# A change to a kernel

A Trainium2 kernel in Tile. Each change is traced through the code before it is run; then its result is given, and at the end why.

## The inputs

From the reference program:

~~~python
kernel_name = 'mk_flamingo_gated_d2_seqx_r8_79eb75'
~~~

The reference program's inputs, by name, type and shape:

~~~text
x: float32 [16, 128, 256]
ctx_2048: float32 [16, 128, 256]
g_xattn: float32 [2]
g_ffn: float32 [2]
L0_xattn_ssm_kernel: float32 [16, 256]
L0_xattn_D: float32 [16]
L0_ffn_w12: float32 [8, 256, 256]
L0_ffn_w3: float32 [8, 256, 128]
L0_ffn_router_w: float32 [8, 256]
L0_ffn_expert_bias: float32 [8]
L0_ffn_sw1: float32 [1024, 256]
L0_ffn_sw2: float32 [1024, 256]
L0_ffn_sw3: float32 [256, 1024]
L1_ffn_Wr: float32 [32, 256]
L1_ffn_br: float32 [32]
L1_ffn_W1: float32 [32, 128, 256]
L1_ffn_W2: float32 [32, 256, 128]
L1_ffn_Ws1: float32 [256, 256]
L1_ffn_Ws2: float32 [256, 256]
~~~

## The kernel

This version passes the check below.

~~~python
from contextlib import ExitStack
import numpy as np
import concourse.bass as bass
import concourse.tile as tile
from concourse import mybir
from concourse._compat import with_exitstack
from concourse.masks import make_causal_mask, make_identity
F32 = mybir.dt.float32
I32 = mybir.dt.int32
U32 = mybir.dt.uint32
AF = mybir.ActivationFunctionType
ALU = mybir.AluOpType
AX = mybir.AxisListType
P = 128
B = 16
D = 256
KC = D // P
EPS = 1e-5
NEG = -3.0e38
CH = 4
NCHUNK = B // CH
TOK = CH * P
SSM_H, SSM_I = 16, 8
HALF = B // 2
E0, SH0 = 8, 8
E1, SH1, TOPK1, G1 = 32, 2, 6, 8
NE1 = E1 + SH1
SPLIT1 = 16
NH, HD = 16, 16
@with_exitstack
def flamingo(ctx: ExitStack, tc: tile.TileContext, a: dict, out: bass.AP):
    nc = tc.nc
    V, S, G, T = nc.vector, nc.scalar, nc.gpsimd, nc.tensor
    base = ctx.enter_context(tc.tile_pool(name="base", bufs=1))
    wpool = ctx.enter_context(tc.tile_pool(name="weights", bufs=1))
    small = ctx.enter_context(tc.tile_pool(name="small", bufs=3))
    psum = ctx.enter_context(tc.tile_pool(name="psum", bufs=2, space=bass.MemoryType.PSUM))
    def bank(tag, name, bufs):
        return psum.tile([P, 512], F32, tag=tag, name=name, bufs=bufs)
    xs = [base.tile([P, D], F32, tag=f"x{b}", name=f"x{b}") for b in range(B)]
    cs = [base.tile([P, D], F32, tag=f"c{b}", name=f"c{b}") for b in range(B)]
    cT = [base.tile([P, KC, HALF, P], F32, tag=f"cT{i}", name=f"cT{i}") for i in range(2)]
    def row(name, n):
        t = base.tile([P, n], F32, tag=name, name=name)
        nc.scalar.dma_start(out=t, in_=bass.AP(tensor=a[name].tensor, offset=0, ap=[[0, P], [1, n]]))
        return t
    tg_x, tg_f = row("g_xattn", 2), row("g_ffn", 2)
    d_row = row("L0_xattn_D", SSM_H)
    bias0 = row("L0_ffn_expert_bias", E0)
    br1 = row("L1_ffn_br", E1)
    rw0 = base.tile([P, KC, E0], F32, tag="rw0", name="rw0")
    nc.scalar.dma_start(out=rw0, in_=a["rw0"])
    rw1 = base.tile([P, KC, E1], F32, tag="rw1", name="rw1")
    nc.scalar.dma_start(out=rw1, in_=a["rw1"])
    def load_half(i):
        for b in range(i * HALF, (i + 1) * HALF):
            nc.sync.dma_start(out=xs[b], in_=a["x"][b])
        for kc in range(KC):
            nc.sync.dma_start(out=cT[i][:, kc], in_=a["ctxT"][kc, :, i * HALF : (i + 1) * HALF, :])
    ident = base.tile([P, P], F32, tag="ident", name="ident")
    make_identity(nc, ident)
    causal = base.tile([P, P], F32, tag="causal", name="causal")
    make_causal_mask(nc, causal, mask_val=NEG)
    io_i = base.tile([P, E1], I32, tag="io_i", name="io_i")
    G.iota(io_i, pattern=[[1, E1]], base=0, channel_multiplier=0)
    io_f = base.tile([P, E1], F32, tag="io_f", name="io_f")
    V.tensor_copy(io_f, io_i)
    pick = base.tile([P, 2], F32, tag="pick", name="pick")
    V.tensor_reduce(pick, ident.rearrange("p (r m d) -> p m r d", m=2, d=HD), AX.XY, ALU.add)
    S.activation(tg_x, tg_x, AF.Tanh)
    S.activation(tg_f, tg_f, AF.Tanh)
    def norm_T(pool, tiles, dst, label):
        n = len(tiles)
        st = small.tile([P, n, 6], F32, tag="st", name=f"st_{label}")
        mv = small.tile([P, n, 2], F32, tag="mv", name=f"mv_{label}")
        rs = small.tile([P, n], F32, tag="rs", name=f"rs_{label}")
        for i, b in enumerate(tiles):
            V.bn_stats(out=st[:, i, :], in_=xs[b])
            V.bn_aggr(out=mv[:, i, :], in_=st[:, i, :])
        V.tensor_scalar_add(rs, mv[:, :, 1], EPS)
        S.activation(rs, rs, AF.Sqrt)
        V.reciprocal(rs, rs)
        for i in range(0, n, 2):
            tp = bank("tr", f"tp_{label}_{i}", 2)
            for k in range(2):
                xn = pool.tile([P, D], F32, tag="xn", name=f"xn_{label}_{i + k}", bufs=3)
                V.tensor_scalar(
                    xn, xs[tiles[i + k]], mv[:, i + k, 0:1], rs[:, i + k : i + k + 1], ALU.subtract, ALU.mult
                )
                for kc in range(KC):
                    at = (k * KC + kc) * P
                    T.transpose(tp[:, at : at + P], xn[:, kc * P : (kc + 1) * P], ident)
            S.copy(dst(i // 2), tp.rearrange("p (k c t) -> p k c t", k=2, c=KC))
    with tc.tile_pool(name="conv", bufs=2) as cv:
        toe = [cv.tile([P, 4, D], F32, tag=f"toe{i}", name=f"toe{i}", bufs=1) for i in range(SSM_H // 4)]
        load_half(0)
        han = []
        for i in range(SSM_H // 2):
            u = cv.tile([P, 2, D], F32, tag="han", name=f"han{i}")
            nc.sync.dma_start(
                out=u,
                in_=bass.AP(tensor=a["ssm_rev"].tensor, offset=i * 2 * (P + D), ap=[[1, P], [P + D, 2], [1, D]]),
            )
            han.append(u)
        load_half(1)
        wB = wpool.tile([P, KC, 2, SH0 * P], F32, tag="wB", name="sw12")
        nc.sync.dma_start(out=wB[:, :, 0], in_=a["sw1"])
        nc.sync.dma_start(out=wB[:, :, 1], in_=a["sw2"])
        wC = wpool.tile([P, SH0 + E0, D], F32, tag="wC", name="sw3w3")
        nc.sync.dma_start(out=wC[:, :SH0], in_=a["sw3"])
        nc.sync.dma_start(out=wC[:, SH0:], in_=a["w3"])
        wA = wpool.tile([P, KC, E0, D], F32, tag="wA", name="w12")
        nc.sync.dma_start(out=wA, in_=a["w12"])
        for b in range(B):
            nc.sync.dma_start(out=cs[b], in_=a["ctx"][b])
        eye2 = cv.tile([P, D], F32, tag="eye2", name="eye2", bufs=1)
        V.memset(eye2, 0.0)
        V.tensor_copy(eye2[:, :P], ident)
        for h in range(SSM_H):
            V.scalar_tensor_tensor(
                toe[h // 4][:, h % 4, :], eye2, d_row[:, h : h + 1], han[h // 2][:, h % 2, ::-1], ALU.mult, ALU.add
            )
        def prepare(i):
            qT = cv.tile([P, KC, HALF, P], F32, tag="qT", name=f"qT{i}")
            norm_T(
                cv,
                list(range(i * HALF, (i + 1) * HALF)),
                lambda j: qT[:, :, 2 * j : 2 * j + 2, :].rearrange("p c k t -> p k c t"),
                f"conv{i}",
            )
            return qT
        def convolve(i, qT):
            oT = cv.tile([P, KC, HALF, P], F32, tag="oT", name=f"oT{i}")
            n = HALF * SSM_I
            for h in range(SSM_H):
                hs = slice(h * SSM_I, (h + 1) * SSM_I)
                kv = cv.tile([P, KC, HALF, SSM_I, SSM_I], F32, tag="kv", name=f"kv{i}_{h}", bufs=2)
                full = [P, HALF, SSM_I, SSM_I]
                for kc in range(KC):
                    c = cT[i][:, kc, :, hs]
                    G.tensor_tensor(
                        kv[:, kc], c.unsqueeze(3).to_broadcast(full), c.unsqueeze(2).to_broadcast(full), ALU.mult
                    )
                t = toe[h // 4][:, h % 4]
                for lb in range(KC):
                    y = bank("mm", f"y{i}_{h}_{lb}", 4)
                    for kc in range(lb + 1):
                        off = (lb - kc) * P
                        T.matmul(
                            y,
                            lhsT=t[:, off : off + P],
                            rhs=kv[:, kc].rearrange("p b i j -> p (b i j)"),
                            start=(kc == 0),
                            stop=(kc == lb),
                        )
                    pr = cv.tile([P, n, SSM_I], F32, tag="pr", name=f"pr{i}_{h}_{lb}", bufs=3)
                    V.tensor_tensor(
                        pr.rearrange("p (b j) i -> p b j i", b=HALF),
                        y.rearrange("p (b i j) -> p b j i", b=HALF, i=SSM_I),
                        qT[:, lb, :, hs].unsqueeze(2).to_broadcast(full),
                        ALU.mult,
                    )
                    V.tensor_reduce(
                        oT[:, lb, :, hs], pr.rearrange("p (b j) i -> p b j i", b=HALF), AX.X, ALU.add
                    )
            for j in range(HALF):
                b = i * HALF + j
                tp = bank("tr", f"to{b}", 2)
                for lb in range(KC):
                    T.transpose(tp[:, lb * P : (lb + 1) * P], oT[:, lb, j, :], ident)
                V.scalar_tensor_tensor(xs[b], tp[:, :D], tg_x[:, 0:1], xs[b], ALU.mult, ALU.add)
        qTs = [prepare(i) for i in range(2)]
        for i in range(2):
            convolve(i, qTs[i])
    work = ctx.enter_context(tc.tile_pool(name="work", bufs=2))
    def chunk_T(c, label):
        xT = work.tile([P, KC, TOK], F32, tag="xT", name=f"xT_{label}{c}")
        norm_T(
            work,
            list(range(c * CH, (c + 1) * CH)),
            lambda j: xT[:, :, 2 * j * P : 2 * (j + 1) * P].rearrange("p c (k t) -> p k c t", k=2),
            f"{label}{c}",
        )
        return xT
    def router(xT, rw, ne, label):
        lg = bank("tr", f"lg_{label}", 2)
        for t in range(CH):
            for kc in range(KC):
                T.matmul(
                    lg[:, t * ne : (t + 1) * ne],
                    lhsT=xT[:, kc, t * P : (t + 1) * P],
                    rhs=rw[:, kc, :],
                    start=(kc == 0),
                    stop=(kc == KC - 1),
                )
        return lg[:, : CH * ne].rearrange("p (t e) -> p t e", t=CH)
    def top_mask(score, n, k, label):
        m8 = small.tile([P, CH, 8], F32, tag="m8", name=f"m8_{label}")
        i8 = small.tile([P, CH, 8], U32, tag="i8", name=f"i8_{label}")
        for t in range(CH):
            V.max(m8[:, t, :], score[:, t, :])
            V.max_index(i8[:, t, :], m8[:, t, :], score[:, t, :])
        f8 = small.tile([P, CH, 8], F32, tag="f8", name=f"f8_{label}")
        V.tensor_copy(f8, i8)
        eq = small.tile([P, CH, k, n], F32, tag=f"eq{n}_{k}", name=f"eq_{label}", bufs=1)
        mask = small.tile([P, CH, n], F32, tag=f"mask{n}", name=f"mask_{label}")
        V.tensor_tensor(
            eq,
            io_f[:, :n].unsqueeze(1).unsqueeze(1).to_broadcast([P, CH, k, n]),
            f8[:, :, :k].unsqueeze(3).to_broadcast([P, CH, k, n]),
            ALU.is_equal,
        )
        V.tensor_reduce(mask, eq.rearrange("p t k n -> p t n k"), AX.X, ALU.add)
        return mask
    def normalised(s, mask, ne, tiny, scale, tg, label):
        w = small.tile([P, CH, ne], F32, tag=f"w{ne}", name=f"w_{label}")
        V.tensor_tensor(w, s, mask, ALU.mult)
        den = small.tile([P, CH], F32, tag="den", name=f"den_{label}")
        V.tensor_reduce(den, w, AX.X, ALU.add)
        V.tensor_scalar_add(den, den, tiny)
        V.reciprocal(den, den)
        V.tensor_scalar(den, den, scale, tg, ALU.mult, ALU.mult)
        gate = small.tile([P, CH, ne], F32, tag=f"gate{ne}", name=f"gate_{label}", bufs=2)
        V.tensor_tensor(gate, w, den.unsqueeze(2).to_broadcast([P, CH, ne]), ALU.mult)
        return gate
    def route0(xT, c):
        lg = router(xT, rw0, E0, f"r0_{c}")
        s = small.tile([P, CH, E0], F32, tag="s0", name=f"s0_{c}")
        S.activation(s, lg, AF.Sigmoid)
        sel = small.tile([P, CH, E0], F32, tag="sel0", name=f"sel0_{c}")
        V.tensor_tensor(sel, s, bias0.unsqueeze(1).to_broadcast([P, CH, E0]), ALU.add)
        mask = top_mask(sel, E0, 2, f"e0_{c}")
        return normalised(s, mask, E0, 1e-9, 1.0, tg_f[:, 0:1], f"r0_{c}")
    def route1(xT, c):
        lg = router(xT, rw1, E1, f"r1_{c}")
        s = small.tile([P, CH, E1], F32, tag="s1", name=f"s1_{c}")
        V.tensor_tensor(s, lg, br1.unsqueeze(1).to_broadcast([P, CH, E1]), ALU.add)
        S.activation(s, s, AF.Sigmoid)
        v = s.rearrange("p t (g q) -> p (t g) q", q=4)
        hi = small.tile([P, CH * G1, 2], F32, tag="hi", name=f"hi_{c}")
        lo = small.tile([P, CH * G1, 2], F32, tag="lo", name=f"lo_{c}")
        V.tensor_tensor(hi, v[:, :, 0:2], v[:, :, 2:4], ALU.max)
        V.tensor_tensor(lo, v[:, :, 0:2], v[:, :, 2:4], ALU.min)
        m1 = small.tile([P, CH * G1], F32, tag="m1", name=f"m1_{c}")
        m2 = small.tile([P, CH * G1], F32, tag="m2", name=f"m2_{c}")
        m3 = small.tile([P, CH * G1], F32, tag="m3", name=f"m3_{c}")
        V.tensor_tensor(m1, hi[:, :, 0], hi[:, :, 1], ALU.max)
        V.tensor_tensor(m2, hi[:, :, 0], hi[:, :, 1], ALU.min)
        V.tensor_tensor(m3, lo[:, :, 0], lo[:, :, 1], ALU.max)
        V.tensor_tensor(m2, m2, m3, ALU.max)
        gw = small.tile([P, CH, G1], F32, tag="gw", name=f"gw_{c}")
        V.tensor_tensor(gw.rearrange("p t g -> p (t g)"), m1, m2, ALU.add)
        gmask = top_mask(gw, G1, 4, f"g1_{c}")
        ms = small.tile([P, CH, E1], F32, tag="ms", name=f"ms_{c}")
        V.tensor_tensor(
            ms.rearrange("p t (g q) -> p (t g) q", q=4),
            v,
            gmask.rearrange("p t g -> p (t g)").unsqueeze(2).to_broadcast([P, CH * G1, 4]),
            ALU.mult,
        )
        mask = top_mask(ms, E1, TOPK1, f"e1_{c}")
        return normalised(s, mask, E1, 1e-20, 2.5, tg_f[:, 1:2], f"r1_{c}")
    def up(w, xT, name):
        ps = bank("mm", name, 4)
        for kc in range(KC):
            T.matmul(ps, lhsT=w(kc), rhs=xT[:, kc, :], start=(kc == 0), stop=(kc == KC - 1))
        return ps
    def down(hids, ws, gate, c, label):
        for t0 in range(0, CH, 2):
            o = bank("o", f"o_{label}_{t0}", 2)
            for k in range(2):
                for j, (h, w) in enumerate(zip(hids, ws)):
                    T.matmul(
                        o[:, k * D : (k + 1) * D],
                        lhsT=h[:, (t0 + k) * P : (t0 + k + 1) * P],
                        rhs=w,
                        start=(j == 0),
                        stop=(j == len(hids) - 1),
                    )
            for k in range(2):
                xb = xs[c * CH + t0 + k]
                V.scalar_tensor_tensor(xb, o[:, k * D : (k + 1) * D], gate(t0 + k), xb, ALU.mult, ALU.add)
    def glu(w1, w2, xT, h, label):
        p1 = up(w1, xT, f"pg_{label}")
        p2 = up(w2, xT, f"pu_{label}")
        s = work.tile([P, TOK], F32, tag="act", name=f"silu_{label}", bufs=3)
        S.activation(s, p1, AF.Silu)
        V.tensor_tensor(h, s, p2, ALU.mult)
    def ffn0(c, xT, gate):
        shared = []
        for j in range(SH0):
            if j % 4 == 0:
                big = work.tile([P, 4, TOK], F32, tag="big", name=f"hs{c}_{j}", bufs=4)
            cols = slice(j * P, (j + 1) * P)
            shared.append(big[:, j % 4, :])
            glu(lambda kc: wB[:, kc, 0, cols], lambda kc: wB[:, kc, 1, cols], xT, shared[j], f"s{c}_{j}")
        pending = lambda: down(
            shared, [wC[:, j, :] for j in range(SH0)], lambda t: tg_f[:, 0:1], c, f"s{c}"
        )
        for e in range(E0):
            h = work.tile([P, TOK], F32, tag="h", name=f"he{c}_{e}", bufs=3)
            glu(lambda kc: wA[:, kc, e, :P], lambda kc: wA[:, kc, e, P:], xT, h, f"e{c}_{e}")
            pending()
            pending = lambda h=h, e=e: down(
                [h], [wC[:, SH0 + e, :]], lambda t: gate[:, t, e : e + 1], c, f"e{c}_{e}"
            )
        pending()
    xT = chunk_T(0, "f0")
    gate = route0(xT, 0)
    for c in range(NCHUNK):
        now = xT, gate
        if c + 1 < NCHUNK:
            xT = chunk_T(c + 1, "f0")
            gate = route0(xT, c + 1)
        ffn0(c, *now)
    n2 = NE1 - SPLIT1
    w1b = wpool.tile([P, KC, SPLIT1, P], F32, tag="wB", name="W1a")
    w2a = wpool.tile([P, SPLIT1, D], F32, tag="wD", name="W2a")
    w1a = wpool.tile([P, KC, n2, P], F32, tag="wA", name="W1b")
    w2b = wpool.tile([P, n2, D], F32, tag="wC", name="W2b")
    nc.sync.dma_start(out=w1b, in_=a["W1"][:, :, :SPLIT1, :])
    nc.sync.dma_start(out=w2a, in_=a["W2"][:, :SPLIT1, :])
    nc.sync.dma_start(out=w1a[:, :, : E1 - SPLIT1], in_=a["W1"][:, :, SPLIT1:, :])
    nc.sync.dma_start(out=w1a[:, :, E1 - SPLIT1 :], in_=a["Ws1"])
    nc.sync.dma_start(out=w2b[:, : E1 - SPLIT1], in_=a["W2"][:, SPLIT1:, :])
    nc.sync.dma_start(out=w2b[:, E1 - SPLIT1 :], in_=a["Ws2"])
    def scores(b, xT):
        kz = work.tile([P, KC, 2, P], F32, tag="kz", name=f"kz{b}")
        for m in range(2):
            V.tensor_scalar_mul(kz[:, :, m, :], cT[b // HALF][:, :, b % HALF, :], pick[:, m : m + 1])
        ex = work.tile([P, NH, P], F32, tag="big", name=f"ex{b}", bufs=4)
        cols = slice((b % CH) * P, (b % CH + 1) * P)
        for r in range(4):
            sc = bank("mm", f"sc{b}_{r}", 4)
            rows = slice(32 * r, 32 * (r + 1))
            for kc in range(KC):
                T.matmul(
                    sc[:, kc * D : (kc + 1) * D],
                    lhsT=xT[rows, kc, cols],
                    rhs=kz[rows, kc].rearrange("p m t -> p (m t)"),
                    start=True,
                    stop=True,
                )
            V.tensor_tensor(
                ex[:, 4 * r : 4 * r + 4, :],
                sc.rearrange("p (h t) -> p h t", t=P),
                causal.unsqueeze(1).to_broadcast([P, 4, P]),
                ALU.add,
            )
        mx = small.tile([P, NH], F32, tag="mx", name=f"mx{b}")
        V.tensor_reduce(mx, ex, AX.X, ALU.max)
        scale = HD**-0.5
        V.tensor_scalar_mul(mx, mx, -scale)
        den = small.tile([P, NH], F32, tag="aden", name=f"aden{b}")
        for i in range(NH):
            S.activation(
                ex[:, i, :], ex[:, i, :], AF.Exp, bias=mx[:, i : i + 1], scale=scale, accum_out=den[:, i : i + 1]
            )
        rd = small.tile([P, NH], F32, tag="rd", name=f"rd{b}")
        V.reciprocal(
            rd.rearrange("p (c r m) -> p r c m", c=KC, m=2), den.rearrange("p (r c m) -> p r c m", c=KC, m=2)
        )
        V.tensor_scalar_mul(rd, rd, tg_x[:, 1:2])
        return ex, rd
    def values(b, ex, rd):
        pT = work.tile([P, NH, P], F32, tag="big", name=f"pT{b}", bufs=4)
        for r in range(4):
            tp = bank("tr", f"pt{b}_{r}", 2)
            for i in range(4):
                T.transpose(tp[:, i * P : (i + 1) * P], ex[:, 4 * r + i, :], ident)
            dst = pT[:, 4 * r : 4 * r + 4, :].rearrange("p h t -> p (h t)")
            (S.copy if r % 2 else V.tensor_copy)(dst, tp)
        o = bank("o", f"av{b}", 2)
        for r in range(4):
            for kc in range(KC):
                for m in range(2):
                    h = 8 * kc + 2 * r + m
                    T.matmul(
                        o[:, h * HD : (h + 1) * HD],
                        lhsT=pT[:, 4 * r + 2 * kc + m, :],
                        rhs=cs[b][:, h * HD : (h + 1) * HD],
                        start=True,
                        stop=True,
                    )
        av = work.tile([P, NH, HD], F32, tag="av", name=f"avs{b}")
        V.tensor_tensor(
            av,
            o[:, :D].rearrange("p (h d) -> p h d", d=HD),
            rd.unsqueeze(2).to_broadcast([P, NH, HD]),
            ALU.mult,
        )
        G.tensor_tensor(xs[b], xs[b], av.rearrange("p h d -> p (h d)"), ALU.add)
    xT = chunk_T(0, "at")
    pending = None
    for b in range(B):
        if b % CH == 0:
            now = xT
            if b + CH < B:
                xT = chunk_T(b // CH + 1, "at")
        got = scores(b, now)
        if pending is not None:
            values(*pending)
        pending = (b, *got)
    values(*pending)
    def hidden1(e, xT, c):
        w = (lambda kc: w1b[:, kc, e, :]) if e < SPLIT1 else (lambda kc: w1a[:, kc, e - SPLIT1, :])
        ps = up(w, xT, f"p1_{c}_{e}")
        r = work.tile([P, TOK], F32, tag="act", name=f"relu_{c}_{e}", bufs=3)
        S.activation(r, ps, AF.Relu)
        h = work.tile([P, TOK], F32, tag="h", name=f"h1_{c}_{e}", bufs=3)
        S.activation(h, r, AF.Square)
        return h
    def ffn1(c, xT, gate):
        pending = None
        for e in range(NE1):
            h = hidden1(e, xT, c)
            if pending is not None:
                pending()
            w = w2a[:, e, :] if e < SPLIT1 else w2b[:, e - SPLIT1, :]
            g = (lambda t, e=e: gate[:, t, e : e + 1]) if e < E1 else (lambda t: tg_f[:, 1:2])
            pending = lambda h=h, w=w, g=g, e=e: down([h], [w], g, c, f"m{c}_{e}")
        pending()
        for b in range(c * CH, (c + 1) * CH):
            nc.sync.dma_start(out=out[b], in_=xs[b])
    xT = chunk_T(0, "f1")
    gate = route1(xT, 0)
    for c in range(NCHUNK):
        now = xT, gate
        if c + 1 < NCHUNK:
            xT = chunk_T(c + 1, "f1")
            gate = route1(xT, c + 1)
        ffn1(c, *now)
def _rows(w):
    w = np.moveaxis(w, -1, 0)
    return np.moveaxis(w.reshape(KC, P, *w.shape[1:]), 0, 1)
def _layout(i):
    blocks = lambda w: np.moveaxis(w.T.reshape(-1, P, w.shape[0]), 0, 1)
    pad = np.zeros((SSM_H, P), np.float32)
    return {
        "x": i["x"],
        "ctx": i["ctx_2048"],
        "ctxT": i["ctx_2048"].transpose(2, 0, 1).reshape(KC, P, B, P),
        "g_xattn": i["g_xattn"],
        "g_ffn": i["g_ffn"],
        "ssm_rev": np.concatenate([i["L0_xattn_ssm_kernel"][:, ::-1], pad], axis=1),
        "L0_xattn_D": i["L0_xattn_D"],
        "L0_ffn_expert_bias": i["L0_ffn_expert_bias"],
        "L1_ffn_br": i["L1_ffn_br"],
        "rw0": _rows(i["L0_ffn_router_w"]),
        "rw1": _rows(i["L1_ffn_Wr"]),
        "w12": _rows(i["L0_ffn_w12"]),
        "w3": i["L0_ffn_w3"].transpose(2, 0, 1),
        "sw1": _rows(i["L0_ffn_sw1"]),
        "sw2": _rows(i["L0_ffn_sw2"]),
        "sw3": blocks(i["L0_ffn_sw3"]),
        "W1": _rows(i["L1_ffn_W1"]),
        "W2": i["L1_ffn_W2"].transpose(2, 0, 1),
        "Ws1": _rows(i["L1_ffn_Ws1"].reshape(SH1, P, D)),
        "Ws2": blocks(i["L1_ffn_Ws2"]),
    }
def kernel(**inputs):
    import concourse.bacc as bacc
    from concourse.bass_utils import run_bass_kernel_spmd
    laid = _layout({k: np.asarray(v) for k, v in inputs.items()})
    nc = bacc.Bacc("TRN2", target_bir_lowering=False, num_devices=1)
    arrays, args = {}, {}
    for name, v in laid.items():
        v = np.ascontiguousarray(v)
        arrays[f"in_{name}"] = v
        args[name] = nc.dram_tensor(f"in_{name}", v.shape, mybir.dt.from_np(v.dtype), kind="ExternalInput").ap()
    out = nc.dram_tensor("out_0", (B, P, D), F32, kind="ExternalOutput").ap()
    with tile.TileContext(nc) as tc:
        flamingo(tc, args, out)
    r = run_bass_kernel_spmd(nc, [arrays], core_ids=[0])
    return r.results[0]["out_0"]
~~~

## The check

Each version is built for the chip and then run in the instruction-level simulator with its race detector on. The run must end, and the outputs must be finite and agree with the reference within bounds. A version can fail by a data race, a semaphore race, a deadlock, NaN or inf, wrong values, a read of memory that it has not written, or a refusal by the build. The simulator fills memory that was never written with NaN and refuses most reads of bytes that still belong to an earlier tile. Tile gives a tile its slot at its first write; tiles of one tag take their slots in the order in which the code first writes them, while other ready work may be reordered; a deadlock over slots is found when the kernel is built. The race detector takes semaphore waits and drains, with what follows from them, as order. Queue order serves between TensorE's matmuls and transposes, except in the row-tile case below; on another engine it does not order a compute instruction's write after an earlier compute instruction's read, whatever the distance. It also counts as data races, when nothing orders them, two engines on one PSUM bank and 32-partition quadrant, reads included; two matmuls from different row tiles of one tiling mode into one bank and quadrant; and two Pool instructions in which different Q7 cores both read or both write the same 16 partitions, the cores being counted from each operand's start partition. A wait on an engine's compute instruction covers its earlier compute instructions. Most reads of SBUF or PSUM bytes last written under another tensor's name are refused, padding included.

## Change 1, to the kernel above

~~~diff
--- before.py
+++ after.py
@@ -7,6 +7,7 @@
 from concourse.masks import make_causal_mask, make_identity
 F32 = mybir.dt.float32
 I32 = mybir.dt.int32
+BF16 = mybir.dt.bfloat16
 U32 = mybir.dt.uint32
 AF = mybir.ActivationFunctionType
 ALU = mybir.AluOpType
@@ -24,8 +25,12 @@
 HALF = B // 2
 E0, SH0 = 8, 8
 E1, SH1, TOPK1, G1 = 32, 2, 6, 8
-NE1 = E1 + SH1
-SPLIT1 = 16
+CAP1 = B * P
+NT1 = B * TOPK1 + E1 - 1
+ROW = D + 2
+W1_ROW = KC * P + D
+W1_END = (E1 + SH1) * W1_ROW
+NACC = 3
 NH, HD = 16, 16
 @with_exitstack
 def flamingo(ctx: ExitStack, tc: tile.TileContext, a: dict, out: bass.AP):
@@ -34,11 +39,11 @@
     base = ctx.enter_context(tc.tile_pool(name="base", bufs=1))
     wpool = ctx.enter_context(tc.tile_pool(name="weights", bufs=1))
     small = ctx.enter_context(tc.tile_pool(name="small", bufs=3))
+    dram = ctx.enter_context(tc.tile_pool(name="dram", bufs=1, space=bass.MemoryType.DRAM))
     psum = ctx.enter_context(tc.tile_pool(name="psum", bufs=2, space=bass.MemoryType.PSUM))
     def bank(tag, name, bufs):
         return psum.tile([P, 512], F32, tag=tag, name=name, bufs=bufs)
     xs = [base.tile([P, D], F32, tag=f"x{b}", name=f"x{b}") for b in range(B)]
-    cs = [base.tile([P, D], F32, tag=f"c{b}", name=f"c{b}") for b in range(B)]
     cT = [base.tile([P, KC, HALF, P], F32, tag=f"cT{i}", name=f"cT{i}") for i in range(2)]
     def row(name, n):
         t = base.tile([P, n], F32, tag=name, name=name)
@@ -67,9 +72,44 @@
     V.tensor_copy(io_f, io_i)
     pick = base.tile([P, 2], F32, tag="pick", name="pick")
     V.tensor_reduce(pick, ident.rearrange("p (r m d) -> p m r d", m=2, d=HD), AX.XY, ALU.add)
+    before_me = base.tile([P, P], BF16, tag="before_me", name="before_me")
+    V.memset(before_me, 1.0)
+    G.affine_select(
+        out=before_me, in_=before_me, pattern=[[1, P]], compare_op=ALU.is_gt, fill=0.0, base=0, channel_multiplier=-1
+    )
+    ones_b = base.tile([P, P], BF16, tag="ones_b", name="ones_b")
+    V.memset(ones_b, 1.0)
+    cum = [base.tile([P, E1], BF16, tag="cum0", name="cum_start")]
+    V.memset(cum[0], 0.0)
+    region = base.tile([P, E1], F32, tag="region", name="region")
+    V.tensor_scalar_mul(region, io_f, float(CAP1))
+    pi = base.tile([P, 1], I32, tag="pi", name="pi")
+    G.iota(pi, pattern=[[0, 1]], base=0, channel_multiplier=1)
+    pf = base.tile([P, 1], F32, tag="pf", name="pf")
+    V.tensor_copy(pf, pi)
+    aside = base.tile([P, 1], I32, tag="aside", name="aside")
+    G.iota(aside, pattern=[[0, 1]], base=B * P, channel_multiplier=1)
+    tokens = base.tile([P, B], I32, tag="tokens", name="tokens")
+    G.iota(tokens, pattern=[[P, B]], base=0, channel_multiplier=1)
+    sent = dram.tile([(E1 + 1) * CAP1, ROW], F32, tag="sent", name="sent")
+    acc = [dram.tile([(B + 1) * P, D], F32, tag=f"acc{i}", name=f"acc{i}") for i in range(NACC)]
+    zero = base.tile([P, ROW], F32, tag="zero", name="zero")
+    G.memset(zero, 0.0)
+    fills = []
+    for i in range(NACC):
+        for b in range(B + 1):
+            nc.scalar.dma_start(out=acc[i][b * P : (b + 1) * P, :], in_=zero[:, :D])
+    for e in range(E1 + 1):
+        n = CAP1 // P
+        fills.append(
+            nc.scalar.dma_start(
+                out=sent[e * CAP1 : (e + 1) * CAP1, :].rearrange("(p n) d -> p n d", n=n),
+                in_=zero.unsqueeze(1).to_broadcast([P, n, ROW]),
+            )
+        )
     S.activation(tg_x, tg_x, AF.Tanh)
     S.activation(tg_f, tg_f, AF.Tanh)
-    def norm_T(pool, tiles, dst, label):
+    def norm_T(pool, tiles, dst, label, keep=None):
         n = len(tiles)
         st = small.tile([P, n, 6], F32, tag="st", name=f"st_{label}")
         mv = small.tile([P, n, 2], F32, tag="mv", name=f"mv_{label}")
@@ -83,7 +123,15 @@
         for i in range(0, n, 2):
             tp = bank("tr", f"tp_{label}_{i}", 2)
             for k in range(2):
-                xn = pool.tile([P, D], F32, tag="xn", name=f"xn_{label}_{i + k}", bufs=3)
+                xn = pool.tile(
+                    [P, D],
+                    F32,
+                    tag="xn" if keep is None else "xnk",
+                    name=f"xn_{label}_{i + k}",
+                    bufs=3 if keep is None else CH,
+                )
+                if keep is not None:
+                    keep.append(xn)
                 V.tensor_scalar(
                     xn, xs[tiles[i + k]], mv[:, i + k, 0:1], rs[:, i + k : i + k + 1], ALU.subtract, ALU.mult
                 )
@@ -103,16 +151,17 @@
             )
             han.append(u)
         load_half(1)
-        wB = wpool.tile([P, KC, 2, SH0 * P], F32, tag="wB", name="sw12")
+        wts = wpool.tile([P, W1_END], F32, tag="w", name="wts0")
+        wB = wts[:, : KC * 2 * SH0 * P].rearrange("p (c k n) -> p c k n", c=KC, k=2)
         nc.sync.dma_start(out=wB[:, :, 0], in_=a["sw1"])
         nc.sync.dma_start(out=wB[:, :, 1], in_=a["sw2"])
-        wC = wpool.tile([P, SH0 + E0, D], F32, tag="wC", name="sw3w3")
+        at = KC * 2 * SH0 * P
+        wC = wts[:, at : at + (SH0 + E0) * D].rearrange("p (b n) -> p b n", n=D)
+        at += (SH0 + E0) * D
         nc.sync.dma_start(out=wC[:, :SH0], in_=a["sw3"])
         nc.sync.dma_start(out=wC[:, SH0:], in_=a["w3"])
-        wA = wpool.tile([P, KC, E0, D], F32, tag="wA", name="w12")
+        wA = wts[:, at : at + KC * E0 * D].rearrange("p (c e n) -> p c e n", c=KC, e=E0)
         nc.sync.dma_start(out=wA, in_=a["w12"])
-        for b in range(B):
-            nc.sync.dma_start(out=cs[b], in_=a["ctx"][b])
         eye2 = cv.tile([P, D], F32, tag="eye2", name="eye2", bufs=1)
         V.memset(eye2, 0.0)
         V.tensor_copy(eye2[:, :P], ident)
@@ -174,7 +223,7 @@
             convolve(i, qTs[i])
     work = ctx.enter_context(tc.tile_pool(name="work", bufs=2))
     def chunk_T(c, label):
-        xT = work.tile([P, KC, TOK], F32, tag="xT", name=f"xT_{label}{c}")
+        xT = work.tile([P, KC, TOK], F32, tag="xT", name=f"xT_{label}{c}", bufs=3)
         norm_T(
             work,
             list(range(c * CH, (c + 1) * CH)),
@@ -194,7 +243,7 @@
                     stop=(kc == KC - 1),
                 )
         return lg[:, : CH * ne].rearrange("p (t e) -> p t e", t=CH)
-    def top_mask(score, n, k, label):
+    def top_mask(score, n, k, label, full=False):
         m8 = small.tile([P, CH, 8], F32, tag="m8", name=f"m8_{label}")
         i8 = small.tile([P, CH, 8], U32, tag="i8", name=f"i8_{label}")
         for t in range(CH):
@@ -211,7 +260,7 @@
             ALU.is_equal,
         )
         V.tensor_reduce(mask, eq.rearrange("p t k n -> p t n k"), AX.X, ALU.add)
-        return mask
+        return (m8, eq, mask) if full else mask
     def normalised(s, mask, ne, tiny, scale, tg, label):
         w = small.tile([P, CH, ne], F32, tag=f"w{ne}", name=f"w_{label}")
         V.tensor_tensor(w, s, mask, ALU.mult)
@@ -258,8 +307,37 @@
             gmask.rearrange("p t g -> p (t g)").unsqueeze(2).to_broadcast([P, CH * G1, 4]),
             ALU.mult,
         )
-        mask = top_mask(ms, E1, TOPK1, f"e1_{c}")
-        return normalised(s, mask, E1, 1e-20, 2.5, tg_f[:, 1:2], f"r1_{c}")
+        m8, eq, mask = top_mask(ms, E1, TOPK1, f"e1_{c}", full=True)
+        den = small.tile([P, CH], F32, tag="den", name=f"den_r1_{c}")
+        V.tensor_reduce(den, m8[:, :, :TOPK1], AX.X, ALU.add)
+        V.tensor_scalar_add(den, den, 1e-20)
+        V.reciprocal(den, den)
+        V.tensor_scalar(den, den, 2.5, tg_f[:, 1:2], ALU.mult, ALU.mult)
+        gate = small.tile([P, CH, TOPK1], F32, tag="gate1", name=f"gate1_{c}", bufs=2)
+        V.tensor_tensor(gate, m8[:, :, :TOPK1], den.unsqueeze(2).to_broadcast([P, CH, TOPK1]), ALU.mult)
+        mb = small.tile([P, CH, E1], BF16, tag="mb", name=f"mb_{c}", bufs=2)
+        V.tensor_copy(mb, mask)
+        ps = bank("tr", f"pos_{c}", 2)
+        for t in range(CH):
+            nxt = base.tile([P, E1], BF16, tag=f"cum{(c * CH + t + 1) % 8}", name=f"cum{c}_{t}")
+            at = slice(t * E1, (t + 1) * E1)
+            T.matmul(ps[:, at], lhsT=before_me, rhs=mb[:, t, :], start=True, stop=False)
+            T.matmul(ps[:, at], lhsT=ones_b, rhs=cum[-1], start=False, stop=True)
+            V.tensor_tensor(nxt, cum[-1], mb[:, t, :], ALU.add)
+            cum.append(nxt)
+        slot = small.tile([P, CH, E1], F32, tag="slot", name=f"slot_{c}", bufs=2)
+        V.tensor_tensor(
+            slot,
+            ps[:, : CH * E1].rearrange("p (t e) -> p t e", t=CH),
+            region.unsqueeze(1).to_broadcast([P, CH, E1]),
+            ALU.add,
+        )
+        V.tensor_tensor(eq, eq, slot.unsqueeze(2).to_broadcast([P, CH, TOPK1, E1]), ALU.mult)
+        dst_f = small.tile([P, CH, TOPK1], F32, tag="dst_f", name=f"dstf_{c}", bufs=2)
+        V.tensor_reduce(dst_f, eq, AX.X, ALU.add)
+        dst = small.tile([P, CH, TOPK1], U32, tag="dst", name=f"dst_{c}", bufs=2)
+        V.tensor_copy(dst, dst_f)
+        return gate, dst
     def up(w, xT, name):
         ps = bank("mm", name, 4)
         for kc in range(KC):
@@ -313,17 +391,11 @@
             xT = chunk_T(c + 1, "f0")
             gate = route0(xT, c + 1)
         ffn0(c, *now)
-    n2 = NE1 - SPLIT1
-    w1b = wpool.tile([P, KC, SPLIT1, P], F32, tag="wB", name="W1a")
-    w2a = wpool.tile([P, SPLIT1, D], F32, tag="wD", name="W2a")
-    w1a = wpool.tile([P, KC, n2, P], F32, tag="wA", name="W1b")
-    w2b = wpool.tile([P, n2, D], F32, tag="wC", name="W2b")
-    nc.sync.dma_start(out=w1b, in_=a["W1"][:, :, :SPLIT1, :])
-    nc.sync.dma_start(out=w2a, in_=a["W2"][:, :SPLIT1, :])
-    nc.sync.dma_start(out=w1a[:, :, : E1 - SPLIT1], in_=a["W1"][:, :, SPLIT1:, :])
-    nc.sync.dma_start(out=w1a[:, :, E1 - SPLIT1 :], in_=a["Ws1"])
-    nc.sync.dma_start(out=w2b[:, : E1 - SPLIT1], in_=a["W2"][:, SPLIT1:, :])
-    nc.sync.dma_start(out=w2b[:, E1 - SPLIT1 :], in_=a["Ws2"])
+    w1 = wpool.tile([P, W1_END], F32, tag="w", name="wts1")
+    for q in range(4):
+        n = E1 * W1_ROW // 4
+        nc.sync.dma_start(out=w1[:, q * n : (q + 1) * n], in_=a["w1e"][:, q * n : (q + 1) * n])
+    nc.sync.dma_start(out=w1[:, E1 * W1_ROW :], in_=a["w1e"][:, E1 * W1_ROW :])
     def scores(b, xT):
         kz = work.tile([P, KC, 2, P], F32, tag="kz", name=f"kz{b}")
         for m in range(2):
@@ -370,6 +442,8 @@
                 T.transpose(tp[:, i * P : (i + 1) * P], ex[:, 4 * r + i, :], ident)
             dst = pT[:, 4 * r : 4 * r + 4, :].rearrange("p h t -> p (h t)")
             (S.copy if r % 2 else V.tensor_copy)(dst, tp)
+        cb = work.tile([P, D], F32, tag="c", name=f"c{b}", bufs=3)
+        nc.sync.dma_start(out=cb, in_=a["ctx"][b])
         o = bank("o", f"av{b}", 2)
         for r in range(4):
             for kc in range(KC):
@@ -378,7 +452,7 @@
                     T.matmul(
                         o[:, h * HD : (h + 1) * HD],
                         lhsT=pT[:, 4 * r + 2 * kc + m, :],
-                        rhs=cs[b][:, h * HD : (h + 1) * HD],
+                        rhs=cb[:, h * HD : (h + 1) * HD],
                         start=True,
                         stop=True,
                     )
@@ -390,6 +464,42 @@
             ALU.mult,
         )
         G.tensor_tensor(xs[b], xs[b], av.rearrange("p h d -> p (h d)"), ALU.add)
+    def hidden1(s, xT, c):
+        at = (E1 + s) * W1_ROW
+        ps = up(lambda kc: w1[:, at + kc * P : at + (kc + 1) * P], xT, f"p1_{c}_{s}")
+        r = work.tile([P, TOK], F32, tag="act", name=f"relu_{c}_{s}", bufs=3)
+        S.activation(r, ps, AF.Relu)
+        h = work.tile([P, TOK], F32, tag="h", name=f"h1_{c}_{s}", bufs=3)
+        S.activation(h, r, AF.Square)
+        return h
+    w_shared = [w1[:, (E1 + s) * W1_ROW + KC * P : (E1 + s + 1) * W1_ROW] for s in range(SH1)]
+    scatters = []
+    def dispatch(c):
+        rows = []
+        xT = work.tile([P, KC, TOK], F32, tag="xT", name=f"xT1_{c}", bufs=3)
+        norm_T(
+            work,
+            list(range(c * CH, (c + 1) * CH)),
+            lambda j: xT[:, :, 2 * j * P : 2 * (j + 1) * P].rearrange("p c (k t) -> p k c t", k=2),
+            f"f1{c}",
+            keep=rows,
+        )
+        gate, dst = route1(xT, c)
+        for t in range(CH):
+            for k in range(TOPK1):
+                row = work.tile([P, ROW], F32, tag="row", name=f"row{c}_{t}_{k}", bufs=6)
+                V.tensor_copy(row[:, :D], rows[t])
+                V.tensor_copy(row[:, D : D + 1].bitcast(I32), tokens[:, c * CH + t : c * CH + t + 1])
+                V.tensor_copy(row[:, D + 1 : D + 2], gate[:, t, k : k + 1])
+                ins = G.indirect_dma_start(
+                    out=sent[:, :],
+                    out_offset=bass.IndirectOffsetOnAxis(ap=dst[:, t, k : k + 1], axis=0),
+                    in_=row,
+                    in_offset=None,
+                )
+                scatters.append(ins)
+        hs = [hidden1(s, xT, c) for s in range(SH1)]
+        down(hs, w_shared, lambda t: tg_f[:, 1:2], c, f"sh{c}")
     xT = chunk_T(0, "at")
     pending = None
     for b in range(B):
@@ -400,41 +510,126 @@
         got = scores(b, now)
         if pending is not None:
             values(*pending)
+            if b % CH == 0:
+                dispatch(b // CH - 1)
         pending = (b, *got)
     values(*pending)
-    def hidden1(e, xT, c):
-        w = (lambda kc: w1b[:, kc, e, :]) if e < SPLIT1 else (lambda kc: w1a[:, kc, e - SPLIT1, :])
-        ps = up(w, xT, f"p1_{c}_{e}")
-        r = work.tile([P, TOK], F32, tag="act", name=f"relu_{c}_{e}", bufs=3)
-        S.activation(r, ps, AF.Relu)
-        h = work.tile([P, TOK], F32, tag="h", name=f"h1_{c}_{e}", bufs=3)
-        S.activation(h, r, AF.Square)
-        return h
-    def ffn1(c, xT, gate):
-        pending = None
-        for e in range(NE1):
-            h = hidden1(e, xT, c)
-            if pending is not None:
-                pending()
-            w = w2a[:, e, :] if e < SPLIT1 else w2b[:, e - SPLIT1, :]
-            g = (lambda t, e=e: gate[:, t, e : e + 1]) if e < E1 else (lambda t: tg_f[:, 1:2])
-            pending = lambda h=h, w=w, g=g, e=e: down([h], [w], g, c, f"m{c}_{e}")
-        pending()
-        for b in range(c * CH, (c + 1) * CH):
-            nc.sync.dma_start(out=out[b], in_=xs[b])
-    xT = chunk_T(0, "f1")
-    gate = route1(xT, 0)
-    for c in range(NCHUNK):
-        now = xT, gate
-        if c + 1 < NCHUNK:
-            xT = chunk_T(c + 1, "f1")
-            gate = route1(xT, c + 1)
-        ffn1(c, *now)
+    dispatch(NCHUNK - 1)
+    for i, ins in enumerate(scatters):
+        for other in scatters[:i]:
+            tc.declare_no_dep(ins.ins, other.ins, reason="no two of the rows sent share a place")
+    ps = bank("tr", "counts", 2)
+    T.matmul(ps[:, :E1], lhsT=ones_b, rhs=cum[-1], start=True, stop=True)
+    cnt = base.tile([P, E1 + 1], F32, tag="cnt", name="cnt")
+    V.memset(cnt, 0.0)
+    V.tensor_copy(cnt[:, :E1], ps[:, :E1])
+    nt_i = base.tile([P, E1], I32, tag="nt_i", name="nt_i")
+    V.tensor_scalar_add(nt_i, cnt[:, :E1], float(P - 1))
+    V.tensor_single_scalar(nt_i, nt_i, 7, op=ALU.logical_shift_right)
+    nt = base.tile([P, E1], F32, tag="nt", name="nt")
+    V.tensor_copy(nt, nt_i)
+    upto = base.tile([P, E1], F32, tag="upto", name="upto")
+    zrow = base.tile([P, E1], F32, tag="zrow", name="zrow")
+    V.memset(zrow, 0.0)
+    V.tensor_tensor_scan(upto, nt, zrow, 0.0, ALU.add, ALU.add)
+    le = base.tile([P, E1], F32, tag="le", name="le")
+    V.tensor_scalar(le, upto, pf, None, ALU.is_le)
+    cols = base.tile([P, 4], F32, tag="cols", name="cols")
+    V.tensor_reduce(cols[:, 0:1], le, AX.X, ALU.add)
+    V.tensor_tensor(nt, nt, le, ALU.mult)
+    V.tensor_reduce(cols[:, 1:2], nt, AX.X, ALU.add)
+    V.tensor_tensor(cols[:, 1:2], pf, cols[:, 1:2], ALU.subtract)
+    oh = base.tile([P, E1], F32, tag="oh", name="oh")
+    V.tensor_scalar(oh, io_f, cols[:, 0:1], None, ALU.is_equal)
+    V.tensor_tensor(oh, oh, cnt[:, :E1], ALU.mult)
+    V.tensor_reduce(cols[:, 2:3], oh, AX.X, ALU.add)
+    V.scalar_tensor_tensor(cols[:, 2:3], cols[:, 1:2], -float(P), cols[:, 2:3], ALU.mult, ALU.add)
+    what = base.tile([P, 3], F32, tag="what", name="what")
+    V.tensor_scalar(what[:, 0:1], cols[:, 0:1], float(CAP1), None, ALU.mult)
+    V.scalar_tensor_tensor(what[:, 0:1], cols[:, 1:2], float(P), what[:, 0:1], ALU.mult, ALU.add)
+    V.tensor_scalar_min(what[:, 0:1], what[:, 0:1], float(E1 * CAP1))
+    V.tensor_scalar(what[:, 1:2], cols[:, 0:1], float(E1 - 1), float(W1_ROW), ALU.min, ALU.mult)
+    V.tensor_copy(what[:, 2:3], cols[:, 2:3])
+    ps = bank("tr", "table", 2)
+    for i in range(3):
+        T.matmul(
+            ps[:, i * P : (i + 1) * P],
+            lhsT=what[:, i : i + 1].to_broadcast([P, P]),
+            rhs=ident,
+            start=True,
+            stop=True,
+        )
+    table = base.tile([P, 2 * P], I32, tag="table", name="table")
+    V.tensor_copy(table, ps[:, : 2 * P])
+    used = base.tile([P, P], I32, tag="used", name="used")
+    V.tensor_scalar(used, ps[:, 2 * P : 3 * P], pf, None, ALU.is_gt)
+    def values_of(engine, at, n, top):
+        return nc.values_load_multi_w_load_instructions(
+            table[0:1, at : at + n],
+            engines=[engine],
+            min_val=0,
+            max_val=top,
+            skip_runtime_bounds_check_because="the table is made of counts that cannot leave it",
+        )[1]
+    GRP = 8
+    for t in range(NT1):
+        if t % GRP == 0:
+            n = min(GRP, NT1 - t)
+            first = values_of(mybir.EngineType.SP, t, n, E1 * CAP1)
+            woff = values_of(mybir.EngineType.PE, P + t, n, (E1 - 1) * W1_ROW)
+        r0, w0 = first[t % GRP], woff[t % GRP]
+        row = work.tile([P, ROW], F32, tag="row", name=f"got{t}", bufs=6)
+        nc.sync.dma_start(out=row, in_=sent[bass.ds(r0, P), :])
+        to = small.tile([P, 1], I32, tag="to", name=f"to{t}", bufs=6)
+        V.tensor_copy(to, aside)
+        V.copy_predicated(to, used[:, t : t + 1], row[:, D : D + 1].bitcast(I32))
+        tp = bank("tr", f"xt{t}", 2)
+        for kc in range(KC):
+            T.transpose(tp[:, kc * P : (kc + 1) * P], row[:, kc * P : (kc + 1) * P], ident)
+        xt = work.tile([P, D], F32, tag="xn", name=f"xts{t}", bufs=3)
+        V.tensor_copy(xt, tp[:, :D])
+        ps = bank("mm", f"eh{t}", 4)
+        for kc in range(KC):
+            T.matmul(
+                ps[:, :P],
+                lhsT=xt[:, kc * P : (kc + 1) * P],
+                rhs=w1[:, bass.ds(w0 + kc * P, P)],
+                start=(kc == 0),
+                stop=(kc == KC - 1),
+            )
+        r = work.tile([P, P], F32, tag="av", name=f"er{t}")
+        S.activation(r, ps[:, :P], AF.Relu)
+        ht = bank("mm", f"et{t}", 4)
+        T.transpose(ht[:, :P], r, ident)
+        h = work.tile([P, P], F32, tag="kz", name=f"ehs{t}")
+        S.activation(h, ht[:, :P], AF.Square)
+        o = bank("o", f"eo{t}", 2)
+        T.matmul(o[:, :D], lhsT=h, rhs=w1[:, bass.ds(w0 + KC * P, D)], start=True, stop=True)
+        y = work.tile([P, D], F32, tag="xnk", name=f"ey{t}", bufs=CH)
+        V.tensor_scalar(y, o[:, :D], row[:, D + 1 : D + 2], None, ALU.mult)
+        G.indirect_dma_start(
+            out=acc[t % NACC][:, :],
+            out_offset=bass.IndirectOffsetOnAxis(ap=to[:, :].bitcast(U32), axis=0),
+            in_=y,
+            in_offset=None,
+            compute_op=ALU.add,
+        )
+    for b in range(B):
+        for i in range(NACC):
+            part = work.tile([P, D], F32, tag="row", name=f"part{b}_{i}", bufs=6)
+            nc.sync.dma_start(out=part, in_=acc[i][b * P : (b + 1) * P, :])
+            V.tensor_tensor(xs[b], xs[b], part, ALU.add)
+        nc.scalar.dma_start(out=out[b], in_=xs[b])
 def _rows(w):
     w = np.moveaxis(w, -1, 0)
     return np.moveaxis(w.reshape(KC, P, *w.shape[1:]), 0, 1)
 def _layout(i):
     blocks = lambda w: np.moveaxis(w.T.reshape(-1, P, w.shape[0]), 0, 1)
+    by_expert = lambda w1, w2: np.concatenate(
+        [np.moveaxis(_rows(w1), 1, 2).reshape(P, -1, KC * P), w2.transpose(2, 0, 1)], axis=2
+    ).reshape(P, -1)
+    ws1 = i["L1_ffn_Ws1"].reshape(SH1, P, D)
+    ws2 = i["L1_ffn_Ws2"].reshape(D, SH1, P).transpose(1, 0, 2)
     pad = np.zeros((SSM_H, P), np.float32)
     return {
         "x": i["x"],
@@ -453,10 +648,7 @@
         "sw1": _rows(i["L0_ffn_sw1"]),
         "sw2": _rows(i["L0_ffn_sw2"]),
         "sw3": blocks(i["L0_ffn_sw3"]),
-        "W1": _rows(i["L1_ffn_W1"]),
-        "W2": i["L1_ffn_W2"].transpose(2, 0, 1),
-        "Ws1": _rows(i["L1_ffn_Ws1"].reshape(SH1, P, D)),
-        "Ws2": blocks(i["L1_ffn_Ws2"]),
+        "w1e": np.concatenate([by_expert(i["L1_ffn_W1"], i["L1_ffn_W2"]), by_expert(ws1, ws2)], axis=1),
     }
 def kernel(**inputs):
     import concourse.bacc as bacc
~~~

### Trace

1. Hunks in order.
- Constants: `CAP1`=2048, `NT1`=16·6+31=127, `ROW`=258, `W1_ROW`=512, `W1_END`=34·512=17408, `NACC`=3.
- A DRAM pool; `cs` removed from base.
- Setup: `before_me`, `ones_b`, the `cum` chain, `region`, `pf`, `aside`, `tokens`, and zero fills of `sent` and `acc`.
- `norm_T` gains `keep` (tag `xnk`, 4 buffers).
- Weights: tags wA to wD become one tag `w`, with views.
- `xT` gets 3 buffers; `top_mask` can return `m8` and `eq`.
- `route1` returns gates and destination rows. `values` loads `cb` itself (tag `c`).
- `dispatch` scatters rows; a count table follows; 127 expert tiles with register offsets; an accumulating scatter; a final sum.
- `_layout`: `w1e` replaces four arrays.

2. Space in SBUF, per partition.
- Base: xs 16384 + cT 16384 + ident and causal 1024 + small constants about 900 + new tiles about 4900 = about 39.6 kB.
- Weights: 17408·4 = 69632, equal to the old 16384+18432+18432+16384.
- Small: about 18.3 kB, since `w32` and `gate32` leave (2560) and new tags add about 2300.
- Work: xT 12288, xn 3072, xnk 4096, row 6·1056=6336, c 3072, act 6144, h 6144, big 32768, kz 4096, av 2048 = 80064.
- The sum is about 207600. The Trainium skill's SBUF page leaves about 208 KiB (212992) per partition, so roughly 5400 bytes remain. The conv pool is about 71.7 kB, below work. It fits.

3. Does `wts` alias wrongly? `wB` takes floats 0–4095, `wC` 4096–8191, `wA` 8192–12287. All three are DMA-written before use. `w1` has the same tag with one buffer, so its first write waits for the release of `wts0` after `ffn0`. Its DMAs cover 4·4096 = 16384 floats, then 16384–17407. No float of `w1` stays unwritten.

4. Weight layout. `_rows(W1)` is [P,KC,E,128]; `moveaxis(…,1,2)` gives [P,E,KC·128], concatenated with W2 as [P,E,256]. Expert e starts at 512e, kc at +128kc, W2 at +256. `ws2` comes to [P,SH1,D], the old `blocks(Ws2)`. The indices `(E1 + s) * W1_ROW + KC * P` agree.

5. Prefix counts. `affine_select` keeps 1 where j−p>0, so `before_me[p,m]`=1 for m>p. The matmul therefore counts earlier tokens in the tile, and `ones_b` with `cum[-1]` adds earlier tiles. `cum` is at most 16 in a partition, exact in bf16; the sums are fp32. `start=True, stop=False`, then `start=False`, run on the same columns back to back, and the next t opens after the previous group has closed. `first_mm` clears bits only and nothing reopens older columns.

6. Can a `cum` slot be overwritten early? Tags run cum1…cum7, and at c=1, t=3 (8%8) cum0. `cum_start` was last read at c=0, t=0. The last is 16%8=0, replacing number 8, read at number 9. All releases precede.

7. Destinations. `eq` is one-hot over e for each k; times `slot` (2048e + position) and summed it gives one row, exact in fp32 (<65536). A token takes an expert once, so all 12288 destinations are distinct. `m8[:, :, :TOPK1]` holds the selected sigmoids, because `ms` is `v` times a 0/1 mask; the gate equals the old product.

8. Slots of `xT` (3). First writes: at0, at1, at2 (b=4), xT1_0 into at0's slot (free after `scores(3)`), at3 (b=8) into xT1_0's, xT1_1 into at1's (free after `scores(7)`). Each predecessor's last reader stands earlier in code. `xnk`: four rows are written, copied 24 times, released, and then comes the next dispatch. No cycle.

9. Is attention data changed too soon? `dispatch(0)` runs after `values(3)`, at b=4. It reads xs 0–3 after their Pool adds, and its `down` adds the shared experts after `norm_T` has read them. at2 reads xs 8–11, untouched.

10. Rows sent. Columns 0–255, 256 and 257 of `row` are written, so all 258 are defined. Token bits go through `bitcast(I32)` copies of ints <2048, which fp32 conversion keeps exact; the DMA has one dtype on both sides.

11. Do the scatters race? `declare_no_dep` drops edges between every pair of scatters. Step 7 shows that their concrete rows are disjoint. The edges to the fills and from the `sent[bass.ds(r0, P), :]` loads are not named in the call. If the tracker kept only the latest whole-tensor writer, a load could miss earlier scatters; the printed lines do not show that history. The list `fills` is never used afterwards, so no fill edge is removed. Scatter i uses a `row` slot freed only by the completion of scatter i−6, so at most six are in flight. This remains the main doubt.

12. Table. `le` counts experts whose cumulative tiles are ≤p, giving the expert index; `nt*le` summed gives its first tile; the remainder is count − 128·(p−first). For p past the total: index 32, no one-hot, remainder ≤0; `what0` is clamped to 65536, `what1` to 31·512=15872. The matmul of broadcast `what` with `ident` gives out[m,n]=what[n,i], the same on every partition. Tiles needed are at most floor((12288+32·127)/128)=127=`NT1`. The count `+127`, shifted right by 7, is on int32.

13. Bounds. Load rows reach 65536+127 < 67584; weight columns reach 15872+512=16384 ≤ 17408. Table columns end at 128+126. The last `n` is min(8,127−120)=7, used at t%8 = 0…6.

14. Expert tile. xt, then hidden [token, hidden], Relu into `r`, transposed in `ht`, Square into `h`, matmul with W2 gives [token, D]. Banks `tr` 2, `mm` 4, `o` 2 total 8, and only written columns are read. VectorE takes one PSUM input in each new instruction, and Pool touches none.

15. Accumulation. `to` starts as 2048+p and takes the token only where remainder>p. The token rows of one tile belong to one expert, so they are unique, and aside rows are unique per partition. This satisfies the DMA page's unique-index rule. Tiles t and t+3 share an `acc`, where no edge is dropped, so Tile keeps them ordered. Rows past the count are filled with zero and give y=0, finite.

16. Final: `part` uses [P,256] of the `row` tag, fully written; three adds, then the output DMA. `cb` is written before its matmuls, in a tag with 3 buffers. The SP queue holds the `w1` loads waiting for `ffn0`, then `cb`; `ffn0` needs neither.

17. Registers. Groups of eight are loaded per engine, SP and PE, through `values_of`. Whether hoisted loads could exhaust registers is not visible; the grouping limits the live set in code order.

18. Weighing. No certain fault was met. The riskiest access is the load from `sent` after scatters with dropped mutual edges; the distinct rows of step 7 and the untouched scatter-to-load edges close it as far as the print shows. The second doubt is register use. Forecast: the version should pass, with a DRAM race as the leading alternative.

Verdict before the run: it passes the check (chance of passing: 69 in 100).

### Result

The version passed the check.

## Why change 1 passed

A near version produced NaN or inf:

~~~text
NonfiniteError: sent_134 has 23736 nan elements, 71.875%
~~~

From that version to this one:

~~~diff
--- before.py
+++ after.py
@@ -94,9 +94,18 @@
     sent = dram.tile([(E1 + 1) * CAP1, ROW], F32, tag="sent", name="sent")
     acc = [dram.tile([(B + 1) * P, D], F32, tag=f"acc{i}", name=f"acc{i}") for i in range(NACC)]
-    zero = base.tile([P, D], F32, tag="zero", name="zero")
+    zero = base.tile([P, ROW], F32, tag="zero", name="zero")
     G.memset(zero, 0.0)
+    fills = []
     for i in range(NACC):
         for b in range(B + 1):
-            nc.scalar.dma_start(out=acc[i][b * P : (b + 1) * P, :], in_=zero)
+            nc.scalar.dma_start(out=acc[i][b * P : (b + 1) * P, :], in_=zero[:, :D])
+    for e in range(E1 + 1):
+        n = CAP1 // P
+        fills.append(
+            nc.scalar.dma_start(
+                out=sent[e * CAP1 : (e + 1) * CAP1, :].rearrange("(p n) d -> p n d", n=n),
+                in_=zero.unsqueeze(1).to_broadcast([P, n, ROW]),
+            )
+        )
     S.activation(tg_x, tg_x, AF.Tanh)
     S.activation(tg_f, tg_f, AF.Tanh)
~~~

The weak place is `row` loaded by `in_=sent[bass.ds(r0, P), :]`: it always takes 128 rows, while the scatters write only as many as an expert received, so a last tile is short and spare tiles start at the clamp 65536. The added loop `for e in range(E1 + 1)` fills all 33·2048 = 67584 rows of `sent`, all `ROW` = 258 columns, and `zero` grew to `ROW` for that. The `fills` list is only appended to; `tc.declare_no_dep` is called on pairs of scatters alone, so nothing printed removes the order from fill to scatter to load.

The near version lacks that loop. Its message says 23736 NaN, 71.875%: a load holds 128·258 = 33024 elements, and 23736 = 92·258. So 92 rows of one 128-row load were likely never written and 36 had been scattered; the message does not name which load. The rule is the check's: the simulator fills memory never written with NaN. With the fill, surplus rows are zero, give zero `y`, and go to rows from 2048 through `aside`. What the near version would do on a chip is not run.

The trace in hindsight. Step 15 decided it: "Rows past the count are filled with zero", with step 13's bound of 67584 rows and step 11 finding no fill edge removed. Recounts agree: work 80064, conv 71680, weights 69632, a total near 207600; 12288 destinations; floor(16352/128) = 127 tiles. The ranking in step 18 put the dropped scatter edges first and did not name the unwritten rows as the chief danger, though it had the line that covers them. The result shows that neither step 11's doubt on earlier scatters nor step 17's on registers became a fault in this build and simulator; it does not show how the tracker keeps earlier scatters, and both doubts rested on lines not printed.

To carry over. When a fixed-size load reads from a DRAM buffer that a data-dependent scatter fills, check that every row and column the load can reach is written beforehand, including short last tiles and the clamped spare region.
